# A change to a kernel

A Trainium2 kernel in raw Bass. Each change is traced through the code before it is run; then its result is given, and at the end why.

## The inputs

From the reference program:

~~~python
kernel_name = 'mk_dlrm_tower_d1_rec_r8_6635b7'
~~~

The reference program's inputs, by name, type and shape:

~~~text
r_dense_x: float32 [2048, 128]
ids: int32 [2048, 26]
tbl_0: float32 [125000, 128]
tbl_1: float32 [1000, 128]
tbl_2: float32 [12500, 128]
tbl_3: float32 [12500, 128]
tbl_4: float32 [12500, 128]
tbl_5: float32 [1000, 128]
tbl_6: float32 [12500, 128]
tbl_7: float32 [1250, 128]
tbl_8: float32 [1000, 128]
tbl_9: float32 [12500, 128]
tbl_10: float32 [1250, 128]
tbl_11: float32 [1250, 128]
tbl_12: float32 [1000, 128]
tbl_13: float32 [1000, 128]
tbl_14: float32 [1000, 128]
tbl_15: float32 [1250, 128]
tbl_16: float32 [12500, 128]
tbl_17: float32 [12500, 128]
tbl_18: float32 [12500, 128]
tbl_19: float32 [1250, 128]
tbl_20: float32 [1250, 128]
tbl_21: float32 [1000, 128]
tbl_22: float32 [1250, 128]
tbl_23: float32 [1250, 128]
tbl_24: float32 [1000, 128]
tbl_25: float32 [1000, 128]
W_top1: float32 [479, 512]
b_top1: float32 [512]
W_top2: float32 [512, 256]
b_top2: float32 [256]
W_top3: float32 [256, 1]
~~~

## The kernel

This version passes the check below.

~~~python
from contextlib import ExitStack
import numpy as np
import concourse.bass as bass
from concourse import mybir
P = 128
B = 2048
D = 128
NF = 27
DENSE = 26
QUAD = 32
SPG = P // QUAD
GROUPS = P // SPG
TILES = B // P
PAIRS = TILES // 2
S2 = 2 * P
ONEHOT = [1, 5, 8, 12, 13, 14]
GATHERED = [f for f in range(26) if f not in ONEHOT]
COLUMN_OF = GATHERED + [DENSE] + ONEHOT
NG = len(GATHERED)
NO = len(ONEHOT)
SPLIT = NO // 2 - 1
OH_ROWS = 1000
OH_K = 8
OH_P = OH_ROWS // OH_K
TCH = 4
TF = (NG + TCH - 1) // TCH
GC = 4
CG = GROUPS // GC
BK = 4
NPAIR = NF * (NF - 1) // 2
HALF = (NF - 1) // 2
TOP = NF - HALF
PITCH = NF + HALF
ZK = 3
ZP = NPAIR // ZK
H1, H2 = 512, 256
M1, M2 = H1 // P, H2 // P
F32 = mybir.dt.float32
F32R = mybir.dt.float32r
I32 = mybir.dt.int32
ALU = mybir.AluOpType
ACT = mybir.ActivationFunctionType
def pair_order():
    return [(g, (g + k) % NF) for g in range(NF) for k in range(1, HALF + 1)]
def top1_row_order():
    first = {}
    for i in range(NF):
        for j in range(i + 1, NF):
            first[(i, j)] = len(first)
    rows = []
    for a, b in pair_order():
        i, j = sorted((COLUMN_OF[a], COLUMN_OF[b]))
        rows.append(first[(i, j)])
    return rows + list(range(NPAIR, NPAIR + D))
def tile_steps(u, first, last):
    if u == 0:
        o = [[("O", 0, NO - 1)]] + [[("O", 1, m)] for m in range(0, SPLIT) if not last]
    else:
        o = [[("O", 1, m)] for m in range(SPLIT, NO - 1) if not last]
    o += [[]] * 4
    mlp = not (first and u == 0)
    z, l1, l2, l3 = ([("Z", 0)], [("L", 1)], [("L", 2)], [("L", 3)]) if mlp else ([], [], [], [])
    t = [[("T", c)] for c in range(TF)]
    g = [[("G", c)] for c in range(GC)]
    if last and u == 1:
        order = [t[0], t[1], z, t[2], l1, t[3], l2, l3] + t[4:] + g
    else:
        order = [t[0], t[1], o[0], t[2], t[3]] + t[4:] + [z, o[1], l1, o[2], l2, o[3], g[0], g[1], l3, g[2], g[3]]
    return [step for part in order for step in part]
def built_tables(u, last):
    if last:
        return []
    return list(range(0, SPLIT + 1)) if u == 0 else list(range(SPLIT + 1, NO))
def build(nc, dense_t, ids, ids_t, w1, b1, w2, b2, w3, out, tables):
    with ExitStack() as ctx:
        def sb(name, shape, dt=F32):
            return ctx.enter_context(nc.sbuf_tensor(name, shape, dt))
        def psum(name, shape):
            return ctx.enter_context(nc.psum_tensor(name, shape, F32))
        def sem(name):
            return ctx.enter_context(nc.semaphore(name))
        ct = sb("ct", [P, 4, GROUPS, SPG, QUAD])
        gat = sb("gat", [P, 2, NG, D])
        idx = sb("idx", [P, 2, 26], I32)
        idb = sb("idb", [P, NO, S2], I32)
        tab_hi = sb("tab_hi", [P, NO, OH_K, D], F32R)
        tab_lo = sb("tab_lo", [P, NO, OH_K, D], F32R)
        ring = sb("ring", [P, 2, OH_K, S2], F32R)
        rowid_i = sb("rowid_i", [P, OH_K], I32)
        rowid = sb("rowid", [P, OH_K])
        ident = sb("ident", [P, P])
        z1 = sb("z1", [P, GROUPS, NF])
        z2 = sb("z2", [P, NF, PITCH])
        zc = sb("zc", [P, NPAIR])
        zt = sb("zt", [P, ZK, P])
        dt = sb("dt", [P, 4, P])
        w1z = sb("w1z", [P, ZK, H1])
        w1d = sb("w1d", [P, H1])
        w2s = sb("w2s", [P, M1, H2])
        w3s = sb("w3s", [P, M2])
        b1s = sb("b1s", [P, M1])
        b2s = sb("b2s", [P, M2])
        h1 = sb("h1", [P, M1, P])
        h2 = sb("h2", [P, M2, P])
        yrow = sb("yrow", [1, P])
        front = psum("front", [P, 2, TCH, P])
        prod = psum("prod", [P, 512])
        gram = psum("gram", [P, 2, CG, P])
        back = psum("back", [P, 512])
        ids_in = [sem(f"ids_in{i}") for i in range(2)]
        dense_in = [sem(f"dense_in{i}") for i in range(4)]
        gathered = [[sem(f"gathered{i}_{c}") for c in range(TF)] for i in range(2)]
        idb_in = [sem(f"idb_in{m}") for m in range(NO)]
        table_in = [sem(f"table_in{m}") for m in range(NO)]
        weights_in = sem("weights_in")
        rowid_made = sem("rowid_made")
        ident_zeroed = sem("ident_zeroed")
        ident_ready = sem("ident_ready")
        rowid_ready = sem("rowid_ready")
        pads_ready = sem("pads_ready")
        hi_ready = sem("hi_ready")
        lo_ready = sem("lo_ready")
        transposed = sem("transposed")
        front_free = sem("front_free")
        built = sem("built")
        used = sem("used")
        prod_free = sem("prod_free")
        gram_done = sem("gram_done")
        gram_act = sem("gram_act")
        gram_dve = sem("gram_dve")
        z1_turned = sem("z1_turned")
        z2_wrapped = sem("z2_wrapped")
        pairs_ready = sem("pairs_ready")
        back_done = sem("back_done")
        back_free = sem("back_free")
        y_out = sem("y_out")
        def static(p, at_most):
            return isinstance(p, int) and p <= at_most
        def fill_columns(c):
            return range(c * TCH, min((c + 1) * TCH, NG))
        def front_bank(par, u, c):
            return (TF * (2 * par + u) + c) % 2
        def ring_half(par, m):
            return (NO * par + m) % 2
        def raw_table(m):
            flat = ct[:, 2:4, :, :, :].rearrange("p s g j f -> p (s g j f)")
            return flat[0:OH_P, m * OH_K * D:(m + 1) * OH_K * D]
        def run_pairs(eng, body):
            body(0, 0, False)
            with eng.Fori(0, (PAIRS - 2) // 2) as i:
                body(2 * i + 1, 1, False)
                body(2 * i + 2, 0, False)
            body(PAIRS - 1, (PAIRS - 1) % 2, True)
        block = ctx.enter_context(nc.Block())
        @block.sync
        def _(sp):
            def load_ids(t, u):
                sp.dma_start(idx[:, u, :], ids[bass.ds(t * P, P), :]).then_inc(ids_in[u], 16)
            def load_dense(t, slot):
                sp.dma_start(dt[:, slot, :], dense_t[:, bass.ds(t * P, P)]).then_inc(dense_in[slot], 16)
            def load_idb(p, m):
                src = ids_t[m:m + 1, bass.ds(p * S2, S2)].unsqueeze(0).to_broadcast([P, 1, S2])
                sp.dma_start(idb[:, m:m + 1, :], src).then_inc(idb_in[m], 16)
            load_ids(0, 0)
            for m in range(NO):
                load_idb(0, m)
                sp.dma_start(raw_table(m), tables[ONEHOT[m]].rearrange("(p k) d -> p (k d)", k=OH_K)
                             ).then_inc(table_in[m], 16)
                if m == 0:
                    load_ids(1, 1)
                    load_dense(0, 0)
                    load_dense(1, 1)
            sp.dma_start(w1z[0:ZP, :, :], w1[0:NPAIR, :].rearrange("(k p) n -> p k n", p=ZP)).then_inc(weights_in, 16)
            sp.dma_start(w1d[:, :], w1[NPAIR:NPAIR + D, :]).then_inc(weights_in, 16)
            sp.dma_start(w2s[:, :, :], w2.rearrange("(k p) n -> p k n", p=P)).then_inc(weights_in, 16)
            with nc.allow_non_contiguous_dma(reason="small vectors, one element per partition"):
                sp.dma_start(w3s[:, :], w3.rearrange("(k p) n -> p (k n)", p=P)).then_inc(weights_in, 16)
                sp.dma_start(b1s[:, :], b1.rearrange("(k p) -> p k", p=P)).then_inc(weights_in, 16)
                sp.dma_start(b2s[:, :], b2.rearrange("(k p) -> p k", p=P)).then_inc(weights_in, 16)
            def pair(p, par, last):
                for u in range(2):
                    t = 2 * p + u
                    if not static(p, 0):
                        sp.wait_ge(transposed, TF * (t - 1))
                        load_ids(t, u)
                        load_dense(t, 2 * par + u)
                    for m in built_tables(u, last):
                        sp.wait_ge(built, OH_K * (NO * p + m + 1))
                        load_idb(p + 1, m)
            run_pairs(sp, pair)
        @block.gpsimd
        def _(pool):
            nc.gpsimd.iota(rowid_i[:, :], pattern=[[1, OH_K]], base=0, channel_multiplier=OH_K).then_inc(rowid_made, 1)
            nc.gpsimd.memset(ident[:, :], 0.0).then_inc(ident_zeroed, 1)
            pool.wait_ge(ident_zeroed, 1)
            nc.gpsimd.affine_select(out=ident[:, :], in_=ident[:, :], compare_op=ALU.not_equal, fill=1.0, base=0,
                                    pattern=[[-1, P]], channel_multiplier=1).then_inc(ident_ready, 1)
            def pair(p, par, last):
                for u in range(2):
                    t = 2 * p + u
                    pool.wait_ge(ids_in[u], 16 * (p + 1))
                    pool.nop(nofuse=True)
                    for c in range(TF):
                        if not static(p, 0):
                            pool.wait_ge(transposed, TF * (t - 2) + c + 1)
                            pool.nop(nofuse=True)
                        for i in fill_columns(c):
                            f = GATHERED[i]
                            nc.gpsimd.indirect_dma_start(
                                out=gat[:, u, i, :], out_offset=None, in_=tables[f][:, :],
                                in_offset=bass.IndirectOffsetOnAxis(ap=idx[:, u, f:f + 1], axis=0),
                            ).then_inc(gathered[u][c], 16)
            run_pairs(pool, pair)
        @block.tensor
        def _(pe):
            def transpose_fill(p, par, u, c):
                t = 2 * p + u
                pe.wait_ge(gathered[u][c], 16 * len(fill_columns(c)) * (p + 1))
                if not (static(p, 0) and TF * t + c < 2):
                    pe.wait_ge(front_free, TF * t + c - 1)
                for n, col in enumerate(fill_columns(c)):
                    ins = nc.tensor.transpose(front[:, front_bank(par, u, c), n, :], gat[:, u, col, :], ident[:, :])
                ins.then_inc(transposed, 1)
            def onehot_products(p, par, m):
                n = NO * p + m
                half = ring_half(par, m)
                if not (static(p, 0) and m == 0):
                    pe.wait_ge(prod_free, n)
                for k in range(OH_K):
                    pe.wait_ge(built, OH_K * n + k + 1)
                    nc.tensor.matmul(prod[:, 0:S2], tab_hi[0:OH_P, m, k, :], ring[0:OH_P, half, k, :],
                                     start=(k == 0), stop=False)
                    nc.tensor.matmul(prod[:, 0:S2], tab_lo[0:OH_P, m, k, :], ring[0:OH_P, half, k, :],
                                     start=False, stop=(k == OH_K - 1)).then_inc(used, 1)
            def gram_chunk(p, par, u, c):
                t = 2 * p + u
                n = GC * t + c
                if c == 0:
                    pe.wait_ge(front_free, TF * (t + 1))
                if not (static(p, 0) and u == 0 and c < 2):
                    pe.wait_ge(gram_act, n - 1)
                    pe.wait_ge(gram_dve, n - 1)
                for i in range(CG):
                    four = ct[:, 2 * par + u, c * CG + i, :, :]
                    ins = nc.tensor.matmul(gram[:, c % 2, i, 0:SPG * NF].rearrange("p (j f) -> p j f", j=SPG),
                                           four.rearrange("p j f -> p (j f)"), four[:, :, 0:NF], start=True, stop=True)
                ins.then_inc(gram_done, 1)
            def transpose_pairs(t):
                pe.wait_ge(pairs_ready, t + 1)
                if not static(t, 0):
                    pe.wait_ge(back_free, BK * t)
                for k in range(ZK):
                    ins = nc.tensor.transpose(back[0:ZP, k * P:(k + 1) * P], zc[:, k * ZP:(k + 1) * ZP], ident[:, :])
                ins.then_inc(back_done, 1)
            def layer(t, n, slot):
                if n == 1 and static(t, 0):
                    pe.wait_ge(weights_in, 16 * 6)
                pe.wait_ge(back_free, BK * t + n)
                if n == 1:
                    for m in range(M1):
                        dst, units = back[:, m * P:(m + 1) * P], slice(m * P, (m + 1) * P)
                        nc.tensor.matmul(dst, w1d[:, units], dt[:, slot, :], start=True, stop=False)
                        for k in range(ZK):
                            ins = nc.tensor.matmul(dst, w1z[0:ZP, k, units], zt[0:ZP, k, :],
                                                   start=False, stop=(k == ZK - 1))
                elif n == 2:
                    for m in range(M2):
                        for k in range(M1):
                            ins = nc.tensor.matmul(back[:, m * P:(m + 1) * P], w2s[:, k, m * P:(m + 1) * P], h1[:, k, :],
                                                   start=(k == 0), stop=(k == M1 - 1))
                else:
                    for k in range(M2):
                        ins = nc.tensor.matmul(back[0:1, 0:P], w3s[:, k:k + 1], h2[:, k, :],
                                               start=(k == 0), stop=(k == M2 - 1))
                ins.then_inc(back_done, 1)
            for m in range(NO - 1):
                pe.wait_ge(hi_ready, m + 1)
                pe.wait_ge(lo_ready, m + 1)
                onehot_products(0, 0, m)
            pe.wait_ge(hi_ready, NO)
            pe.wait_ge(lo_ready, NO)
            pe.wait_ge(ident_ready, 1)
            pe.wait_ge(pads_ready, 2)
            def pair(p, par, last):
                for u in range(2):
                    t = 2 * p + u
                    for kind, *q, n in tile_steps(u, static(p, 0), last):
                        if kind == "T":
                            transpose_fill(p, par, u, n)
                        elif kind == "O":
                            onehot_products(p + q[0], (par + q[0]) % 2, n)
                        elif kind == "G":
                            gram_chunk(p, par, u, n)
                        elif kind == "Z":
                            transpose_pairs(t - 1)
                        else:
                            layer(t - 1, n, (2 * par + u - 1) % 4)
            run_pairs(pe, pair)
            transpose_pairs(TILES - 1)
            for n in (1, 2, 3):
                layer(TILES - 1, n, (TILES - 1) % 4)
        @block.scalar
        def _(act):
            def copy_products(p, par, m):
                act.wait_ge(used, OH_K * (NO * p + m + 1))
                src = prod[:, 0:S2].rearrange("p (s j g) -> p s j g", s=2, j=SPG)
                dst = ct[:, 2 * par:2 * par + 2, :, :, NG + 1 + m].rearrange("p s g j -> p s j g")
                nc.scalar.copy(dst, src).then_inc(prod_free, 1)
            def copy_fill(p, par, u, c):
                t = 2 * p + u
                slot = 2 * par + u
                act.wait_ge(transposed, TF * t + c + 1)
                if c == 2:
                    act.wait_ge(dense_in[slot], (16 * (p // 2 + 1)) if isinstance(p, int) else 8 * (p + (2 - par)))
                    nc.scalar.copy(ct[:, slot, :, :, NG].rearrange("p g j -> p j g"),
                                   dt[:, slot, :].rearrange("p (j g) -> p j g", j=SPG))
                cols = fill_columns(c)
                src = front[:, front_bank(par, u, c), 0:len(cols), :].rearrange("p f (j g) -> p f j g", j=SPG)
                nc.scalar.copy(ct[:, slot, :, :, cols.start:cols.stop].rearrange("p g j f -> p f j g"), src
                               ).then_inc(front_free, 1)
            def copy_gram(p, u, c):
                t = 2 * p + u
                act.wait_ge(gram_done, GC * t + c + 1)
                if c == 0 and not (static(p, 0) and u == 0):
                    act.wait_ge(z1_turned, t)
                for j in (0, 1):
                    ins = nc.scalar.copy(z1[QUAD * j:QUAD * (j + 1), c * CG:(c + 1) * CG, :],
                                         gram[QUAD * j:QUAD * (j + 1), c % 2, :, NF * j:NF * (j + 1)])
                ins.then_inc(gram_act, 1)
            def copy_pairs(t):
                act.wait_ge(back_done, BK * t + 1)
                nc.scalar.copy(zt[0:ZP, :, :].rearrange("p k s -> p (k s)"), back[0:ZP, 0:ZK * P]).then_inc(back_free, 1)
            def finish_layer(t, n):
                act.wait_ge(back_done, BK * t + n + 1)
                if n < 3:
                    h, bias, blocks = ((h1, b1s, M1), (h2, b2s, M2))[n - 1]
                    for m in range(blocks):
                        ins = nc.scalar.activation(h[:, m, :], back[:, m * P:(m + 1) * P], ACT.Relu, bias=bias[:, m:m + 1])
                    ins.then_inc(back_free, 1)
                else:
                    if not static(t, 0):
                        act.wait_ge(y_out, 16 * t)
                    nc.scalar.copy(yrow[0:1, :], back[0:1, 0:P]).then_inc(back_free, 1)
                    act.wait_ge(back_free, BK * (t + 1))
                    act.dma_start(out[bass.ds(t * P, P), :].rearrange("s a -> a s"), yrow[0:1, :]).then_inc(y_out, 16)
            for m in range(NO):
                act.wait_ge(table_in[m], 16)
                nc.scalar.copy(tab_hi[0:OH_P, m, :, :].rearrange("p k d -> p (k d)"), raw_table(m)).then_inc(hi_ready, 1)
                if m == 2:
                    act.wait_ge(pads_ready, 1)
                if m >= 2:
                    copy_products(0, 0, m - 2)
            for m in range(NO - 2, NO - 1):
                copy_products(0, 0, m)
            act.wait_ge(pads_ready, 2)
            act.wait_ge(weights_in, 16 * 6)
            def pair(p, par, last):
                for u in range(2):
                    t = 2 * p + u
                    for kind, *q, n in tile_steps(u, static(p, 0), last):
                        if kind == "T":
                            copy_fill(p, par, u, n)
                        elif kind == "O":
                            copy_products(p + q[0], (par + q[0]) % 2, n)
                        elif kind == "G":
                            copy_gram(p, u, n)
                        elif kind == "Z":
                            copy_pairs(t - 1)
                        else:
                            finish_layer(t - 1, n)
            run_pairs(act, pair)
            copy_pairs(TILES - 1)
            for n in (1, 2, 3):
                finish_layer(TILES - 1, n)
            act.wait_ge(y_out, 16 * TILES)
        @block.vector
        def _(dve):
            dve.wait_ge(rowid_made, 1)
            nc.vector.tensor_copy(rowid[:, :], rowid_i[:, :]).then_inc(rowid_ready, 1)
            nc.vector.memset(ct[:, 0:2, :, :, NF:QUAD], 0.0).then_inc(pads_ready, 1)
            dve.wait_ge(rowid_ready, 1)
            def build_onehots(p, par, m):
                n = NO * p + m
                dve.wait_ge(idb_in[m], 16 * (p + 1))
                for k in range(OH_K):
                    if not (static(p, 0) and m < 2):
                        dve.wait_ge(used, OH_K * (n - 2) + k + 1)
                    nc.vector.tensor_scalar(ring[0:OH_P, ring_half(par, m), k, :], idb[0:OH_P, m, :],
                                            rowid[0:OH_P, k:k + 1], None, ALU.is_equal).then_inc(built, 1)
            def copy_gram(p, u, c):
                t = 2 * p + u
                dve.wait_ge(gram_done, GC * t + c + 1)
                if c == 0 and not (static(p, 0) and u == 0):
                    dve.wait_ge(z1_turned, t)
                for j in (2, 3):
                    ins = nc.vector.tensor_copy(z1[QUAD * j:QUAD * (j + 1), c * CG:(c + 1) * CG, :],
                                                gram[QUAD * j:QUAD * (j + 1), c % 2, :, NF * j:NF * (j + 1)])
                ins.then_inc(gram_dve, 1)
            def pick_pairs(t):
                dve.wait_ge(gram_act, GC * (t + 1))
                dve.wait_ge(gram_dve, GC * (t + 1))
                if not static(t, 0):
                    dve.wait_ge(pairs_ready, t)
                nc.vector.transpose(z2[:, :, 0:QUAD], z1[:, :, :].rearrange("p g f -> p f g")).then_inc(z1_turned, 1)
                dve.wait_ge(z1_turned, t + 1)
                nc.vector.tensor_copy(z2[:, TOP:NF, NF:PITCH], z2[:, TOP:NF, 0:HALF]).then_inc(z2_wrapped, 1)
                if not static(t, 0):
                    dve.wait_ge(back_done, BK * (t - 1) + 1)
                nc.vector.tensor_copy(zc[:, 0:TOP * HALF].rearrange("p (g k) -> p g k", k=HALF), windows(z2, 0, TOP))
                dve.wait_ge(z2_wrapped, t + 1)
                nc.vector.tensor_copy(zc[:, TOP * HALF:NPAIR].rearrange("p (g k) -> p g k", k=HALF),
                                      windows(z2, TOP, HALF)).then_inc(pairs_ready, 1)
            for m in range(NO):
                dve.wait_ge(hi_ready, m + 1)
                nc.vector.tensor_sub(tab_lo[0:OH_P, m, :, :].rearrange("p k d -> p (k d)"), raw_table(m),
                                     tab_hi[0:OH_P, m, :, :].rearrange("p k d -> p (k d)")).then_inc(lo_ready, 1)
                build_onehots(0, 0, m)
            dve.wait_ge(lo_ready, NO)
            nc.vector.memset(ct[:, 2:4, :, :, NF:QUAD], 0.0).then_inc(pads_ready, 1)
            def pair(p, par, last):
                for u in range(2):
                    if not (static(p, 0) and u == 0):
                        pick_pairs(2 * p + u - 1)
                    for m in built_tables(u, last):
                        build_onehots(p + 1, 1 - par, m)
                    for c in range(GC):
                        copy_gram(p, u, c)
            run_pairs(dve, pair)
            pick_pairs(TILES - 1)
def windows(z2, row, n):
    flat = z2[:, :, :].rearrange("p g f -> p (g f)")
    start = row * PITCH + row + 1
    rows = flat[:, start:start + (n - 1) * (PITCH + 1) + HALF]
    return bass.AP(tensor=rows.tensor, offset=rows.offset, ap=[list(rows.ap[0]), [PITCH + 1, n], [1, HALF]])
def kernel(**inputs):
    import concourse.bacc as bacc
    from concourse.bass_utils import run_bass_kernel_spmd as run
    nc = bacc.Bacc("TRN2", target_bir_lowering=False, num_devices=1)
    laid = {
        "dense_t": np.asarray(inputs["r_dense_x"]).T,
        "ids": inputs["ids"],
        "ids_t": np.ascontiguousarray(np.asarray(inputs["ids"]).T[ONEHOT]),
        "w1": np.asarray(inputs["W_top1"])[top1_row_order()],
        "b1": inputs["b_top1"],
        "w2": inputs["W_top2"],
        "b2": inputs["b_top2"],
        "w3": inputs["W_top3"],
    }
    for f in range(26):
        laid[f"tbl_{f}"] = inputs[f"tbl_{f}"]
    arrays, aps = {}, {}
    for name, a in laid.items():
        a = np.ascontiguousarray(a)
        arrays["in_" + name] = a
        aps[name] = nc.dram_tensor("in_" + name, a.shape, mybir.dt.from_np(a.dtype), kind="ExternalInput").ap()
    out = nc.dram_tensor("out_y", (B, 1), F32, kind="ExternalOutput").ap()
    tables = [aps.pop(f"tbl_{f}") for f in range(26)]
    build(nc, out=out, tables=tables, **aps)
    r = run(nc, [arrays], core_ids=[0])
    return r.results[0]["out_y"]
~~~

## The check

Each version is built for the chip and then run in the instruction-level simulator with its race detector on. The run must end, and the outputs must be finite and agree with the reference within bounds. A version can fail by a data race, a semaphore race, a deadlock, NaN or inf, wrong values, a read of memory that it has not written, or a refusal by the build. The simulator fills memory that was never written with NaN and refuses most reads of bytes that still belong to an earlier tile.

## Change 1, to the kernel above

~~~diff
--- before.py
+++ after.py
@@ -14,10 +14,13 @@
 PAIRS = TILES // 2
 S2 = 2 * P
 ONEHOT = [1, 5, 8, 12, 13, 14]
-GATHERED = [f for f in range(26) if f not in ONEHOT]
+EXTRA = [21, 24]
+GATHERED = [f for f in range(26) if f not in ONEHOT + EXTRA] + EXTRA
 COLUMN_OF = GATHERED + [DENSE] + ONEHOT
 NG = len(GATHERED)
 NO = len(ONEHOT)
+NX = len(EXTRA)
+NT = NO + NX
 SPLIT = NO // 2 - 1
 OH_ROWS = 1000
 OH_K = 8
@@ -54,22 +57,22 @@
     return rows + list(range(NPAIR, NPAIR + D))
 def tile_steps(u, first, last):
     if u == 0:
-        o = [[("O", 0, NO - 1)]] + [[("O", 1, m)] for m in range(0, SPLIT) if not last]
+        o = [[("O", 0, NO - 1)]]
+        o += [[("O", 0, m)] for m in range(NO, NT)] if last else [[("O", 1, m)] for m in range(0, SPLIT)]
     else:
-        o = [[("O", 1, m)] for m in range(SPLIT, NO - 1) if not last]
-    o += [[]] * 4
+        o = [[("O", 1, m)] for m in range(SPLIT, NO - 1)]
     mlp = not (first and u == 0)
     z, l1, l2, l3 = ([("Z", 0)], [("L", 1)], [("L", 2)], [("L", 3)]) if mlp else ([], [], [], [])
     t = [[("T", c)] for c in range(TF)]
     g = [[("G", c)] for c in range(GC)]
     if last and u == 1:
-        order = [t[0], t[1], z, t[2], l1, t[3], l2, l3] + t[4:] + g
+        order = t[:-1] + [z, t[-1]] + g
     else:
-        order = [t[0], t[1], o[0], t[2], t[3]] + t[4:] + [z, o[1], l1, o[2], l2, o[3], g[0], g[1], l3, g[2], g[3]]
+        order = [t[0], t[1], o[0]] + t[2:] + [z, o[1], l1, o[2], l2, g[0], g[1], l3, g[2], g[3]]
     return [step for part in order for step in part]
-def built_tables(u, last):
-    if last:
-        return []
+TAIL = [("L", TILES - 2, 1, 0), ("Z", TILES - 1, 0, 0), ("L", TILES - 2, 2, 1), ("L", TILES - 1, 1, 2),
+        ("L", TILES - 2, 3, 3), ("L", TILES - 1, 2, 4), ("L", TILES - 1, 3, 6)]
+def built_tables(u):
     return list(range(0, SPLIT + 1)) if u == 0 else list(range(SPLIT + 1, NO))
 def build(nc, dense_t, ids, ids_t, w1, b1, w2, b2, w3, out, tables):
     with ExitStack() as ctx:
@@ -82,9 +85,9 @@
         ct = sb("ct", [P, 4, GROUPS, SPG, QUAD])
         gat = sb("gat", [P, 2, NG, D])
         idx = sb("idx", [P, 2, 26], I32)
-        idb = sb("idb", [P, NO, S2], I32)
-        tab_hi = sb("tab_hi", [P, NO, OH_K, D], F32R)
-        tab_lo = sb("tab_lo", [P, NO, OH_K, D], F32R)
+        idb = sb("idb", [P, NT, S2], I32)
+        tab_hi = sb("tab_hi", [P, NT, OH_K, D], F32R)
+        tab_lo = sb("tab_lo", [P, NT, OH_K, D], F32R)
         ring = sb("ring", [P, 2, OH_K, S2], F32R)
         rowid_i = sb("rowid_i", [P, OH_K], I32)
         rowid = sb("rowid", [P, OH_K])
@@ -102,16 +105,17 @@
         b2s = sb("b2s", [P, M2])
         h1 = sb("h1", [P, M1, P])
         h2 = sb("h2", [P, M2, P])
-        yrow = sb("yrow", [1, P])
+        yrow = sb("yrow", [1, 2, P])
         front = psum("front", [P, 2, TCH, P])
         prod = psum("prod", [P, 512])
         gram = psum("gram", [P, 2, CG, P])
         back = psum("back", [P, 512])
+        tail_banks = [back[:, :]] + [front[:, i, :, :].rearrange("p f s -> p (f s)") for i in range(2)]
         ids_in = [sem(f"ids_in{i}") for i in range(2)]
         dense_in = [sem(f"dense_in{i}") for i in range(4)]
         gathered = [[sem(f"gathered{i}_{c}") for c in range(TF)] for i in range(2)]
-        idb_in = [sem(f"idb_in{m}") for m in range(NO)]
-        table_in = [sem(f"table_in{m}") for m in range(NO)]
+        idb_in = [sem(f"idb_in{m}") for m in range(NT)]
+        table_in = [sem(f"table_in{m}") for m in range(NT)]
         weights_in = sem("weights_in")
         rowid_made = sem("rowid_made")
         ident_zeroed = sem("ident_zeroed")
@@ -133,11 +137,16 @@
         pairs_ready = sem("pairs_ready")
         back_done = sem("back_done")
         back_free = sem("back_free")
+        tail_done = sem("tail_done")
+        tail_free = sem("tail_free")
         y_out = sem("y_out")
+        y_last = sem("y_last")
         def static(p, at_most):
             return isinstance(p, int) and p <= at_most
-        def fill_columns(c):
-            return range(c * TCH, min((c + 1) * TCH, NG))
+        def fill_columns(c, last=False):
+            return range(c * TCH, min((c + 1) * TCH, NG - NX * last))
+        def product_column(m):
+            return NG + 1 + m if m < NO else NG - NX + m - NO
         def front_bank(par, u, c):
             return (TF * (2 * par + u) + c) % 2
         def ring_half(par, m):
@@ -162,9 +171,9 @@
                 src = ids_t[m:m + 1, bass.ds(p * S2, S2)].unsqueeze(0).to_broadcast([P, 1, S2])
                 sp.dma_start(idb[:, m:m + 1, :], src).then_inc(idb_in[m], 16)
             load_ids(0, 0)
-            for m in range(NO):
-                load_idb(0, m)
-                sp.dma_start(raw_table(m), tables[ONEHOT[m]].rearrange("(p k) d -> p (k d)", k=OH_K)
+            for m in range(NT):
+                load_idb(0 if m < NO else PAIRS - 1, m)
+                sp.dma_start(raw_table(m), tables[(ONEHOT + EXTRA)[m]].rearrange("(p k) d -> p (k d)", k=OH_K)
                              ).then_inc(table_in[m], 16)
                 if m == 0:
                     load_ids(1, 1)
@@ -184,7 +193,7 @@
                         sp.wait_ge(transposed, TF * (t - 1))
                         load_ids(t, u)
                         load_dense(t, 2 * par + u)
-                    for m in built_tables(u, last):
+                    for m in () if last else built_tables(u):
                         sp.wait_ge(built, OH_K * (NO * p + m + 1))
                         load_idb(p + 1, m)
             run_pairs(sp, pair)
@@ -204,7 +213,7 @@
                         if not static(p, 0):
                             pool.wait_ge(transposed, TF * (t - 2) + c + 1)
                             pool.nop(nofuse=True)
-                        for i in fill_columns(c):
+                        for i in fill_columns(c, last):
                             f = GATHERED[i]
                             nc.gpsimd.indirect_dma_start(
                                 out=gat[:, u, i, :], out_offset=None, in_=tables[f][:, :],
@@ -213,12 +222,13 @@
             run_pairs(pool, pair)
         @block.tensor
         def _(pe):
-            def transpose_fill(p, par, u, c):
+            def transpose_fill(p, par, u, c, last):
                 t = 2 * p + u
-                pe.wait_ge(gathered[u][c], 16 * len(fill_columns(c)) * (p + 1))
+                cols = fill_columns(c, last)
+                pe.wait_ge(gathered[u][c], 16 * len(fill_columns(c)) * p + 16 * len(cols))
                 if not (static(p, 0) and TF * t + c < 2):
                     pe.wait_ge(front_free, TF * t + c - 1)
-                for n, col in enumerate(fill_columns(c)):
+                for n, col in enumerate(cols):
                     ins = nc.tensor.transpose(front[:, front_bank(par, u, c), n, :], gat[:, u, col, :], ident[:, :])
                 ins.then_inc(transposed, 1)
             def onehot_products(p, par, m):
@@ -245,20 +255,14 @@
                     ins = nc.tensor.matmul(gram[:, c % 2, i, 0:SPG * NF].rearrange("p (j f) -> p j f", j=SPG),
                                            four.rearrange("p j f -> p (j f)"), four[:, :, 0:NF], start=True, stop=True)
                 ins.then_inc(gram_done, 1)
-            def transpose_pairs(t):
-                pe.wait_ge(pairs_ready, t + 1)
-                if not static(t, 0):
-                    pe.wait_ge(back_free, BK * t)
+            def transpose_pairs(bank):
                 for k in range(ZK):
-                    ins = nc.tensor.transpose(back[0:ZP, k * P:(k + 1) * P], zc[:, k * ZP:(k + 1) * ZP], ident[:, :])
-                ins.then_inc(back_done, 1)
-            def layer(t, n, slot):
-                if n == 1 and static(t, 0):
-                    pe.wait_ge(weights_in, 16 * 6)
-                pe.wait_ge(back_free, BK * t + n)
+                    ins = nc.tensor.transpose(bank[0:ZP, k * P:(k + 1) * P], zc[:, k * ZP:(k + 1) * ZP], ident[:, :])
+                return ins
+            def layer(bank, n, slot):
                 if n == 1:
                     for m in range(M1):
-                        dst, units = back[:, m * P:(m + 1) * P], slice(m * P, (m + 1) * P)
+                        dst, units = bank[:, m * P:(m + 1) * P], slice(m * P, (m + 1) * P)
                         nc.tensor.matmul(dst, w1d[:, units], dt[:, slot, :], start=True, stop=False)
                         for k in range(ZK):
                             ins = nc.tensor.matmul(dst, w1z[0:ZP, k, units], zt[0:ZP, k, :],
@@ -266,19 +270,19 @@
                 elif n == 2:
                     for m in range(M2):
                         for k in range(M1):
-                            ins = nc.tensor.matmul(back[:, m * P:(m + 1) * P], w2s[:, k, m * P:(m + 1) * P], h1[:, k, :],
+                            ins = nc.tensor.matmul(bank[:, m * P:(m + 1) * P], w2s[:, k, m * P:(m + 1) * P], h1[:, k, :],
                                                    start=(k == 0), stop=(k == M1 - 1))
                 else:
                     for k in range(M2):
-                        ins = nc.tensor.matmul(back[0:1, 0:P], w3s[:, k:k + 1], h2[:, k, :],
+                        ins = nc.tensor.matmul(bank[0:1, 0:P], w3s[:, k:k + 1], h2[:, k, :],
                                                start=(k == 0), stop=(k == M2 - 1))
-                ins.then_inc(back_done, 1)
+                return ins
             for m in range(NO - 1):
                 pe.wait_ge(hi_ready, m + 1)
                 pe.wait_ge(lo_ready, m + 1)
                 onehot_products(0, 0, m)
-            pe.wait_ge(hi_ready, NO)
-            pe.wait_ge(lo_ready, NO)
+            pe.wait_ge(hi_ready, NT)
+            pe.wait_ge(lo_ready, NT)
             pe.wait_ge(ident_ready, 1)
             pe.wait_ge(pads_ready, 2)
             def pair(p, par, last):
@@ -286,27 +290,40 @@
                     t = 2 * p + u
                     for kind, *q, n in tile_steps(u, static(p, 0), last):
                         if kind == "T":
-                            transpose_fill(p, par, u, n)
+                            transpose_fill(p, par, u, n, last)
                         elif kind == "O":
                             onehot_products(p + q[0], (par + q[0]) % 2, n)
                         elif kind == "G":
                             gram_chunk(p, par, u, n)
                         elif kind == "Z":
-                            transpose_pairs(t - 1)
+                            pe.wait_ge(pairs_ready, t)
+                            if not static(t, 1):
+                                pe.wait_ge(back_free, BK * (t - 1))
+                            transpose_pairs(back).then_inc(back_done, 1)
                         else:
-                            layer(t - 1, n, (2 * par + u - 1) % 4)
+                            if static(t, 1):
+                                pe.wait_ge(weights_in, 16 * 6)
+                            pe.wait_ge(back_free, BK * (t - 1) + n)
+                            layer(back, n, (2 * par + u - 1) % 4).then_inc(back_done, 1)
             run_pairs(pe, pair)
-            transpose_pairs(TILES - 1)
-            for n in (1, 2, 3):
-                layer(TILES - 1, n, (TILES - 1) % 4)
+            for i, (kind, t, n, before) in enumerate(TAIL):
+                if i == 0:
+                    pe.wait_ge(back_free, BK * t + 1)
+                if before:
+                    pe.wait_ge(tail_free, before)
+                if kind == "Z":
+                    pe.wait_ge(pairs_ready, t + 1)
+                    transpose_pairs(tail_banks[i % 3]).then_inc(tail_done, 1)
+                else:
+                    layer(tail_banks[i % 3], n, t % 4).then_inc(tail_done, 1)
         @block.scalar
         def _(act):
             def copy_products(p, par, m):
                 act.wait_ge(used, OH_K * (NO * p + m + 1))
                 src = prod[:, 0:S2].rearrange("p (s j g) -> p s j g", s=2, j=SPG)
-                dst = ct[:, 2 * par:2 * par + 2, :, :, NG + 1 + m].rearrange("p s g j -> p s j g")
+                dst = ct[:, 2 * par:2 * par + 2, :, :, product_column(m)].rearrange("p s g j -> p s j g")
                 nc.scalar.copy(dst, src).then_inc(prod_free, 1)
-            def copy_fill(p, par, u, c):
+            def copy_fill(p, par, u, c, last):
                 t = 2 * p + u
                 slot = 2 * par + u
                 act.wait_ge(transposed, TF * t + c + 1)
@@ -314,7 +331,7 @@
                     act.wait_ge(dense_in[slot], (16 * (p // 2 + 1)) if isinstance(p, int) else 8 * (p + (2 - par)))
                     nc.scalar.copy(ct[:, slot, :, :, NG].rearrange("p g j -> p j g"),
                                    dt[:, slot, :].rearrange("p (j g) -> p j g", j=SPG))
-                cols = fill_columns(c)
+                cols = fill_columns(c, last)
                 src = front[:, front_bank(par, u, c), 0:len(cols), :].rearrange("p f (j g) -> p f j g", j=SPG)
                 nc.scalar.copy(ct[:, slot, :, :, cols.start:cols.stop].rearrange("p g j f -> p f j g"), src
                                ).then_inc(front_free, 1)
@@ -327,31 +344,24 @@
                     ins = nc.scalar.copy(z1[QUAD * j:QUAD * (j + 1), c * CG:(c + 1) * CG, :],
                                          gram[QUAD * j:QUAD * (j + 1), c % 2, :, NF * j:NF * (j + 1)])
                 ins.then_inc(gram_act, 1)
-            def copy_pairs(t):
-                act.wait_ge(back_done, BK * t + 1)
-                nc.scalar.copy(zt[0:ZP, :, :].rearrange("p k s -> p (k s)"), back[0:ZP, 0:ZK * P]).then_inc(back_free, 1)
-            def finish_layer(t, n):
-                act.wait_ge(back_done, BK * t + n + 1)
-                if n < 3:
-                    h, bias, blocks = ((h1, b1s, M1), (h2, b2s, M2))[n - 1]
-                    for m in range(blocks):
-                        ins = nc.scalar.activation(h[:, m, :], back[:, m * P:(m + 1) * P], ACT.Relu, bias=bias[:, m:m + 1])
-                    ins.then_inc(back_free, 1)
-                else:
-                    if not static(t, 0):
-                        act.wait_ge(y_out, 16 * t)
-                    nc.scalar.copy(yrow[0:1, :], back[0:1, 0:P]).then_inc(back_free, 1)
-                    act.wait_ge(back_free, BK * (t + 1))
-                    act.dma_start(out[bass.ds(t * P, P), :].rearrange("s a -> a s"), yrow[0:1, :]).then_inc(y_out, 16)
-            for m in range(NO):
+            def copy_pairs(bank, free):
+                nc.scalar.copy(zt[0:ZP, :, :].rearrange("p k s -> p (k s)"), bank[0:ZP, 0:ZK * P]).then_inc(free, 1)
+            def finish_layer(bank, n, free):
+                h, bias, blocks = ((h1, b1s, M1), (h2, b2s, M2))[n - 1]
+                for m in range(blocks):
+                    ins = nc.scalar.activation(h[:, m, :], bank[:, m * P:(m + 1) * P], ACT.Relu, bias=bias[:, m:m + 1])
+                ins.then_inc(free, 1)
+            def store_result(bank, t, row, free, count, stored):
+                nc.scalar.copy(yrow[0:1, row, :], bank[0:1, 0:P]).then_inc(free, 1)
+                act.wait_ge(free, count)
+                act.dma_start(out[bass.ds(t * P, P), :].rearrange("s a -> a s"), yrow[0:1, row, :]).then_inc(stored, 16)
+            for m in range(NT):
                 act.wait_ge(table_in[m], 16)
                 nc.scalar.copy(tab_hi[0:OH_P, m, :, :].rearrange("p k d -> p (k d)"), raw_table(m)).then_inc(hi_ready, 1)
                 if m == 2:
                     act.wait_ge(pads_ready, 1)
-                if m >= 2:
+                if 2 <= m <= NO:
                     copy_products(0, 0, m - 2)
-            for m in range(NO - 2, NO - 1):
-                copy_products(0, 0, m)
             act.wait_ge(pads_ready, 2)
             act.wait_ge(weights_in, 16 * 6)
             def pair(p, par, last):
@@ -359,20 +369,36 @@
                     t = 2 * p + u
                     for kind, *q, n in tile_steps(u, static(p, 0), last):
                         if kind == "T":
-                            copy_fill(p, par, u, n)
+                            copy_fill(p, par, u, n, last)
                         elif kind == "O":
                             copy_products(p + q[0], (par + q[0]) % 2, n)
                         elif kind == "G":
                             copy_gram(p, u, n)
                         elif kind == "Z":
-                            copy_pairs(t - 1)
+                            act.wait_ge(back_done, BK * (t - 1) + 1)
+                            copy_pairs(back, back_free)
                         else:
-                            finish_layer(t - 1, n)
+                            act.wait_ge(back_done, BK * (t - 1) + n + 1)
+                            if n < 3:
+                                finish_layer(back, n, back_free)
+                            else:
+                                if not static(t, 1):
+                                    act.wait_ge(y_out, 16 * (t - 1))
+                                store_result(back, t - 1, 0, back_free, BK * t, y_out)
             run_pairs(act, pair)
-            copy_pairs(TILES - 1)
-            for n in (1, 2, 3):
-                finish_layer(TILES - 1, n)
-            act.wait_ge(y_out, 16 * TILES)
+            act.wait_ge(y_out, 16 * (TILES - 2))
+            for i, (kind, t, n, _) in enumerate(TAIL):
+                act.wait_ge(tail_done, i + 1)
+                if kind == "Z":
+                    copy_pairs(tail_banks[i % 3], tail_free)
+                elif n < 3:
+                    finish_layer(tail_banks[i % 3], n, tail_free)
+                elif t == TILES - 2:
+                    store_result(tail_banks[i % 3], t, 0, tail_free, i + 1, y_out)
+                else:
+                    store_result(tail_banks[i % 3], t, 1, tail_free, i + 1, y_last)
+            act.wait_ge(y_out, 16 * (TILES - 1))
+            act.wait_ge(y_last, 16)
         @block.vector
         def _(dve):
             dve.wait_ge(rowid_made, 1)
@@ -381,7 +407,7 @@
             dve.wait_ge(rowid_ready, 1)
             def build_onehots(p, par, m):
                 n = NO * p + m
-                dve.wait_ge(idb_in[m], 16 * (p + 1))
+                dve.wait_ge(idb_in[m], 16 * (p + 1) if m < NO else 16)
                 for k in range(OH_K):
                     if not (static(p, 0) and m < 2):
                         dve.wait_ge(used, OH_K * (n - 2) + k + 1)
@@ -410,19 +436,22 @@
                 dve.wait_ge(z2_wrapped, t + 1)
                 nc.vector.tensor_copy(zc[:, TOP * HALF:NPAIR].rearrange("p (g k) -> p g k", k=HALF),
                                       windows(z2, TOP, HALF)).then_inc(pairs_ready, 1)
-            for m in range(NO):
+            for m in range(NT):
                 dve.wait_ge(hi_ready, m + 1)
                 nc.vector.tensor_sub(tab_lo[0:OH_P, m, :, :].rearrange("p k d -> p (k d)"), raw_table(m),
                                      tab_hi[0:OH_P, m, :, :].rearrange("p k d -> p (k d)")).then_inc(lo_ready, 1)
-                build_onehots(0, 0, m)
-            dve.wait_ge(lo_ready, NO)
+                if m < NO:
+                    build_onehots(0, 0, m)
+            dve.wait_ge(lo_ready, NT)
             nc.vector.memset(ct[:, 2:4, :, :, NF:QUAD], 0.0).then_inc(pads_ready, 1)
             def pair(p, par, last):
                 for u in range(2):
                     if not (static(p, 0) and u == 0):
                         pick_pairs(2 * p + u - 1)
-                    for m in built_tables(u, last):
+                    for m in () if last else built_tables(u):
                         build_onehots(p + 1, 1 - par, m)
+                    for m in range(NO, NT) if last and u == 0 else ():
+                        build_onehots(p, par, m)
                     for c in range(GC):
                         copy_gram(p, u, c)
             run_pairs(dve, pair)
@@ -439,7 +468,7 @@
     laid = {
         "dense_t": np.asarray(inputs["r_dense_x"]).T,
         "ids": inputs["ids"],
-        "ids_t": np.ascontiguousarray(np.asarray(inputs["ids"]).T[ONEHOT]),
+        "ids_t": np.ascontiguousarray(np.asarray(inputs["ids"]).T[ONEHOT + EXTRA]),
         "w1": np.asarray(inputs["W_top1"])[top1_row_order()],
         "b1": inputs["b_top1"],
         "w2": inputs["W_top2"],
~~~

### Trace

1. The diff, hunk by hunk.
   - Constants: `EXTRA = [21, 24]` moves to the end of `GATHERED`; NX = 2, NT = 8; NG, NO and TF stay 20, 6, 5.
   - `tile_steps`: the last pair gains ("O", 0, 6) and ("O", 0, 7) at u = 0; order changed; `TAIL` added; `built_tables` loses `last`.
   - SBUF: `idb`, `tab_hi`, `tab_lo` grow to NT; `yrow` has two rows. `tail_banks` aliases `back` and both `front` banks.
   - Semaphores: `tail_done`, `tail_free`, `y_last`; more `idb_in`, `table_in`.
   - `fill_columns(c, last)`, `product_column(m)`.
   - SP loads eight tables and the last pair's ids for m = 6, 7. Pool gathers fewer columns in the last pair.
   - PE: gathered count, helper forms of Z and L, hi/lo waits of NT, the tail.
   - ACT: same split, eight-table prologue, tail. DVE: eight lo parts, two extra one-hot builds in the last pair. Host: `ids_t` has eight rows.

2. Space. Bytes per partition: ct 65536, gat 20480, idx 208, idb 8192, tab_hi and tab_lo 65536, ring 16384, row ids 64, ident 512, z1 3456, z2 4320, zc 1404, zt 1536, dt 2048, w1z 6144, w1d 2048, w2s 4096, small vectors 32, h1 2048, h2 1024, yrow 1024. The sum is 206092. The Trainium skill's SBUF page gives about 208 KiB, 212992, so it fits. `raw_table(7)` ends at element 8192, and ct slots 2 and 3 hold 2 × 4096 = 8192. Fits exactly. The input list gives tables 21 and 24 1000 rows each, which the loads into `raw_table`, OH_P = 125 partitions of OH_K = 8 rows, need.

3. Does the longer prologue deadlock? ACT at m = 2..6 copies products 0..4, as the old two loops did. At m = 6 it issues hi 7 first, then waits `used` 40. Product 4 needs `prod_free` 4 (products 0..3, copied by m = 5) and lo 5. DVE's m = 5 build needs `used` up to 32, product 3, which needs prod_free 3, given at ACT m = 4. DVE m = 6 and 7 need only hi 7 and hi 8. PE then waits for both at 8. No cycle. The raw tables in slots 2 and 3 are overwritten by the second pads memset after lo_ready 8, and by products for pair 1 after PE passes both waits. Ordered.

4. Gather counts. For c = 4, pairs 0..6 add 64 each and the last adds 32. The wait at p = 7 is 64·7 + 32 = 480, the full total. Columns 16 and 17 are then filled; `product_column(6)` = 18 and `product_column(7)` = 19, which match GATHERED[18] = 21 and GATHERED[19] = 24. `COLUMN_OF` drives the weight rows through the same list. Values agree.

5. Product numbering in the last pair, p = 7, par = 1. Products 5, 6, 7 have n = 47, 48, 49 and ring halves 11 % 2 = 1, 12 % 2 = 0, 13 % 2 = 1. DVE builds n = 48 after `used` 8·46 + k + 1 and n = 49 after 8·47 + k + 1; product 47 is issued by PE early in tile 14, before it needs 48. The ids wait is 16 for m ≥ 6, loaded once. No deadlock and no ring overwrite.

6. Who orders the copies of products 48 and 49 into ct before the gram reads them? The order for u = 0 is
   `[t[0], t[1], o[0]] + t[2:] + [z, o[1], l1, o[2], l2, g[0], g[1], l3, g[2], g[3]]`.
   In the last pair o[1] is product 6 and o[2] is product 7, both for the current pair, whereas in other pairs these slots hold products for the next pair.
   - `gram_chunk` at t = 14, c = 0 waits `front_free` ≥ TF·15 = 75. ACT gives 75 with copy_fill c = 4, before z and before both product copies.
   - It also waits gram_act and gram_dve ≥ 56 − 1 = 55, given by tile 13's chunks.
   - Neither count includes `prod_free`.

7. Could the layer waits between them carry the order? PE at l1 waits back_free ≥ 4·13 + 1 = 53, given by ACT's Z. At l2 it waits back_free ≥ 54, given by the last activation of ACT's l1. ACT's order is z, copy of product 48, l1, copy of product 49, l2. ScalarE is strict FIFO per the Trainium skill's PSUM page, so column 18's copy precedes the increment to 54 and that column is covered. Column 19's copy comes after l1, so 54 says nothing of it. Its `prod_free` increment to 50 would be awaited only by a product with n = 50, and none exists.

8. Do the bytes truly meet? `copy_products(7, 1, 7)` writes `ct[:, 2:4, :, :, 19]`. The gram matmul of g[0] reads `four = ct[:, 2, 0..7, :, :]`, all 32 columns stationary and 0:27 moving, so column 19 is in both operands. ACT can start this copy only after `used` = 8·50 = 400, the last matmul of product 49. PE goes from that matmul to l2, then g[0], with no wait on the copy. The later l3 wait for back_free 55, which ACT gives after its l2 and hence after the copy, stands only behind g[0] and g[1] on PE. So g[0] and g[1] of tile 14 read column 19 of slot 2 with nothing ordering them after the write. Tile 15's gram comes after that l3 wait and is safe.

9. The tail. Z of tile 14 leaves back_free 57, awaited by item 0. `front` banks are free after front_free 80, waited before tile 15's gram. Items 2, 3, 4, 5, 6 wait tail_free 1, 2, 3, 4, 6, covering h1, zt with bank 0, h2 with bank 1, the new h1 with bank 2, and the new h2 with bank 0. ACT overwrites zt, h1 and h2 after tail_done 2, 4 and 6, each past the PE reader of the old data. y_out reaches 240 and y_last 16. This closes.

10. Weighing. Counts, numbering, space and tail hold. The remaining fault is in the last pair: ACT's write of ct column 19 against PE's gram read in tile 14, with no wait between. The missing order is structural on every schedule, so the race detector should name it. If the read came early it would get finite stale values from an earlier pair, which is secondary. The forecast is a data race.

Verdict before the run: it fails with a data race (chance of passing: 4 in 100).

### Result

The version failed with a data race.

~~~text
RaceCondition: Single-core race (core 0)
WRITE(ct) without proper synchronization with prior op READ(ct) which is PE instruction #1951, but this WRITE is only synchronized with PE instructions through #1942.
Prior Instruction I-2626 :  PE Matmult wait:S[gram_dve]>=55 out=[dt.float32@gram_set:[[2048, 128], [1, 108]]] in=[dt.float32@ct_set+8192:[[16384, 128], [32, 4], [1, 27]], dt.float32@ct_set+8192:[[16384, 128], [1, 128]]] start_tensor_calc=True stop_tensor_calc=True tile_size=(128, 128) tile_position=(0, 0) 
Current Instruction I-3336 : ACT TensorCopy wait:S[used]>=400 out=[dt.float32@ct_set+8211:[[16384, 128], [4096, 2], [32, 4], [128, 32]]] in=[dt.float32@prod_set:[[512, 128], [1, 256]]]  update:S[prod_free]++1
~~~

## Trying a fix

Steps 6 to 8 found this fault: the prior op waits `gram_dve` 55 and reads ct from 8192; the ACT write starts at 8211, column 19, after `used` 400. PE must wait for `prod_free` 50, which covers both extra columns, before tile 14's first gram chunk.

~~~diff
--- before.py
+++ after.py
@@ -295,4 +295,6 @@
                             onehot_products(p + q[0], (par + q[0]) % 2, n)
                         elif kind == "G":
+                            if last and u == 0 and n == 0:
+                                pe.wait_ge(prod_free, NO * p + NT)
                             gram_chunk(p, par, u, n)
                         elif kind == "Z":
~~~

At p = 7 the count is 6 * 7 + 8 = 50, the increment of product 49's copy. ACT makes that copy before its l2 and needs only `used` 400 and l1, which PE has issued before the new wait, so no cycle arises. Later gram chunks follow the same wait in PE order. Space is unchanged. The remaining risk is a second fault in the tail or the prologue, whose counts close when recounted. Chance of passing: 91 in 100.

The patched version passed the check.

The patched version passed, which confirms that the missing wait was the one failure the check found; it was not run on a chip. The patch cures the fault: PE now waits for the last product copy before the first read of column 19. The wait could equally stand in `gram_chunk`, beside the `front_free` wait, if `last` were passed in and the same condition kept.

## Why change 1 failed

The deciding rule comes from the code and the message: a read is ordered after another engine's write only by a wait on a count raised at or after that write. Before the change, the o[1] and o[2] products belonged to the next pair, and product 5 at `o[0]` was copied before the fills that raise `front_free` to 75.

The Trainium skill's architecture page calls unsynchronised access to the same memory a real hazard, so a chip could read a stale column 19 in the first two gram chunks of tile 14. This was not run on a chip.

The trace in hindsight. The forecast of a data race was right, and by the real cause. Steps 7 and 8 decided it, and both hold. Recounted: 206092 bytes, 480 for the gathers, n = 47, 48, 49, `used` 400, `front_free` 75 and `y_out` 240 all hold. Column 18 rests on ScalarE order in step 7, but the code also closes it directly, since product 49 waits `prod_free` ≥ 49. The patched version keeps the prologue, ring, gather counts and tail unchanged, so its pass supports steps 3, 4, 5 and 9.

To carry over. When a step that fed the next iteration is reused in the last one to feed the current iteration, check that the consumer waits for a count raised at or after the last producer's write, and not only for counts raised by that engine's earlier work.
